# A change to a kernel

A Trainium2 kernel in raw Bass. Each change is traced through the code before it is run; then its result is given, and at the end why.

## The inputs

The reference program's inputs, by name, type and shape:

~~~text
x: float32 [8, 128, 256]
ctx_2048: float32 [8, 128, 256]
mask_BxSxS2_ff0: float32 [8, 128, 128]
mask_BxS2_bk0: bool [8, 128]
g_xattn: float32 [4]
g_ffn: float32 [4]
L0_xattn_ssm_kernel: float32 [16, 256]
L0_xattn_D: float32 [16]
L0_ffn_router_w: float32 [32, 256]
L0_ffn_e_bias: float32 [32]
L0_ffn_W_gate: float32 [32, 256, 128]
L0_ffn_W_up: float32 [32, 256, 128]
L0_ffn_W_down: float32 [32, 128, 256]
L0_ffn_shared_gate: float32 [256, 256]
L0_ffn_shared_up: float32 [256, 256]
L0_ffn_shared_down: float32 [256, 256]
L1_xattn_Wq: float32 [256, 256]
L1_xattn_bq: float32 [256]
L1_xattn_Wkv: float32 [256, 512]
L1_xattn_bkv: float32 [512]
L1_xattn_Wp: float32 [256, 256]
L1_xattn_bp: float32 [256]
L1_ffn_router_w: float32 [16, 256]
L1_ffn_router_bias: float32 [16]
L1_ffn_Wu: float32 [16, 256, 128]
L1_ffn_Wg: float32 [16, 256, 128]
L1_ffn_Wd: float32 [16, 128, 256]
L1_ffn_Su: float32 [1, 256, 256]
L1_ffn_Sg: float32 [1, 256, 256]
L1_ffn_Sd: float32 [1, 256, 256]
L2_xattn_Wq: float32 [256, 256]
L2_xattn_bq: float32 [256]
L2_xattn_Wk: float32 [256, 256]
L2_xattn_bk: float32 [256]
L2_xattn_Wv: float32 [256, 256]
L2_xattn_bv: float32 [256]
L2_ffn_gate_w: float32 [1024, 256]
L2_ffn_gate_b: float32 [1024]
L2_ffn_val_w: float32 [1024, 256]
L2_ffn_val_b: float32 [1024]
L2_ffn_out_w: float32 [256, 1024]
L2_ffn_out_b: float32 [256]
L3_ffn_Wg: float32 [256, 8]
L3_ffn_w1: float32 [8, 256, 1024]
L3_ffn_w2: float32 [8, 1024, 256]
~~~

## The kernel

This version passes the check below. Parts that the changes do not touch are left out, as marked.

~~~python
from contextlib import ExitStack
import concourse.bass as bass
from concourse import mybir
P = 128
NT = 8
T = P * NT
D = 256
DC = D // P
LN_EPS = 1e-5
MAGIC = 12582912.0
F32 = mybir.dt.float32
BF16 = mybir.dt.bfloat16
# ... lines 13 to 17 left out
ARENA = 25 * 1024
class Chain:
    def __init__(self, eng, sem):
        self.eng, self.sem, self.n = eng, sem, 0
# ... lines 22 to 24 left out
    def wait(self):
        self.eng.wait_ge(self.sem, self.n)
# ... lines 27 to 29 left out
def build(nc, A, out):
    ctx = ExitStack()
    sems = {}
    def sem(name):
        if name not in sems:
            sems[name] = ctx.enter_context(nc.semaphore(name))
        return sems[name]
    def sb(name, shape, dt=F32):
        return ctx.enter_context(nc.sbuf_tensor(name, shape, dt))
    with ctx:
        psum = ctx.enter_context(nc.psum_tensor("psum", [P, 8 * 512], F32))
        bank = [psum[:, i * 512:(i + 1) * 512] for i in range(8)]
        x = sb("x", [P, NT, D])
        xn = sb("xn", [P, NT, D])
        xnT = sb("xnT", [P, DC, T])
        ctok = sb("ctok", [P, NT, D])
        cT = sb("cT", [P, DC, T])
# ... lines 47 to 57 left out
        arena = sb("arena", [P, ARENA])
        wring = sb("wring", [P, 10 * 1024])
        class Region:
            def __init__(self, buf, size):
                self.buf, self.at, self.size = buf, 0, size
            def f32(self, *shape):
# ... lines 64 to 66 left out
                v = self.buf[:, self.at:self.at + n]
                self.at += n
                assert self.at <= self.size, self.at
                return shaped(v, shape)
            def bf16(self, *shape):
                n = 1
                for s in shape:
                    n *= s
                words = (n + 1) // 2
                v = self.buf[:, self.at:self.at + words].bitcast(BF16)
                self.at += words
                assert self.at <= self.size, self.at
                return shaped(v, shape)
# ... lines 80 to 125 left out
        def evacuate_T(act, dst, blocks, ready, k):
            for half in range(2):
                for c in range(DC):
                    act.wait_ge(blocks, 4 * k + 2 * half + c + 1)
                    nc.scalar.copy(dst[:, c, half * 512:(half + 1) * 512], bank[2 * half + c][:]).then_inc(ready, 1)
# ... lines 131 to 143 left out
        r = Region(arena, ARENA)
        toep = r.f32(H0, L)
        cTr = r.f32(DC, T)
# ... lines 147 to 150 left out
        z = r.f32(DC, T)
# ... lines 152 to 162 left out
        def l0x_scalar(act):
# ... lines 164 to 168 left out
            def copy_cTr():
                for half in range(2):
                    for c in range(DC):
                        act.wait_ge(sem("cTr_blocks"), 2 * half + c + 1)
                        nc.scalar.copy(cTr[:, c, half * 512:(half + 1) * 512], bank[4 + 2 * half + c]).then_inc(sem("cTr_ready"), 1)
# ... lines 174 to 258 left out
        class Moe:
            BIG = 8192.0
            def __init__(self, name, E, K, C, gate, rows_buf, r, stores, earlier=None):
# ... lines 262 to 268 left out
                self.x_dram = nc.dram_tensor(f"{name}_x_dram", [self.slots + K * T, D], F32)
# ... lines 270 to 290 left out
            def sem(self, what):
                return sem(f"moe_{what}")
            def wait(self, eng, what, n):
                eng.wait_ge(self.sem(what), n + self.before.get(what, 0))
# ... lines 295 to 303 left out
            def constants(self, pool):
                nc.gpsimd.iota(self.code_base[:], pattern=[[-self.C, self.E]], base=int(self.BIG), channel_multiplier=0,
                               allow_small_or_imprecise_dtypes=True).then_inc(self.sem("consts"), 1)
                nc.gpsimd.iota(self.spare[:], pattern=[[P, NT], [T, self.K]], base=self.slots, channel_multiplier=1,
# ... lines 308 to 368 left out
            def rows_scalar(self, act):
                n = 0
                for g0 in range(0, self.blocks, 4):
                    for c in range(DC):
                        self.wait(act, "rowsT_blocks", n + 1)
                        w = min(4, self.blocks - g0) * P
                        nc.scalar.copy(self.rowsT[:, c, g0 * P:g0 * P + w], bank[2 + n % 2][:, 0:w]).then_inc(self.sem("rowsT_ready"), 1)
# ... lines 376 to 406 left out
        class Dense:
# ... lines 408 to 411 left out
            def sem(self, what):
                return sem(f"dense_{what}")
            def wait(self, eng, what, n):
                per_chunk = 4 if what in ("down_done", "x_added") else 2
                eng.wait_ge(self.sem(what), n + per_chunk * self.earlier)
# ... lines 417 to 495 left out
        before = sb("before", [P, P], BF16)
# ... lines 497 to 501 left out
        r = Region(arena, ARENA)
# ... lines 503 to 515 left out
        sh_hid = r.f32(2, T)
# ... lines 517 to 596 left out
        def l0f_scalar(act):
# ... lines 598 to 603 left out
            with act.Fori(0, E0 // RING0) as it:
                for s in range(RING0 + 2):
# ... lines 606 to 611 left out
                    if s >= 2:
                        act.wait_ge(sem("w0_used"), e - 1)
                        nc.scalar.copy(y0[0:C0, bass.ds(e - 2, 1), :].rearrange("p o d -> p (o d)"), bank[2 + s % 2][0:C0, 0:D])\
                          .then_inc(sem("y0_ready"), 1)
                act.wait_ge(sem("y0_ready"), it * RING0 + RING0)
                act.dma_start(moe0.y_dram[bass.ds(it * RING0 * C0, RING0 * C0), :].rearrange("(e c) d -> c e d", c=C0),
                              y0[0:C0, bass.ds(it * RING0, RING0), :]).then_inc(moe0.sem("y_stored"), 16)
        def l0f_vector(dve, seq):
            ln_vector(dve, seq, 1)
            dve.wait_ge(sem("scores0_ready"), 1)
            dve.wait_ge(sem("l0f_small_loaded"), 48)
            seq.mark(nc.vector.memset(gval[:, :, NG0:2 * NG0], NONE))
            seq.mark(nc.vector.memset(mval[:, :, E0:E0 + 8], NONE))
            seq.step(nc.vector.tensor_tensor(biased, scores0, bcast(ebias[:], 1, NT), ALU.add))
            m = biased.rearrange("p t (g m) -> p (t g) m", m=GE)
            hi1, lo1, hi2, lo2, top, mid, low, second = gtmp
            seq.mark(nc.vector.tensor_tensor(hi1, m[:, :, 0], m[:, :, 1], ALU.max))
            seq.mark(nc.vector.tensor_tensor(lo1, m[:, :, 0], m[:, :, 1], ALU.min))
            seq.mark(nc.vector.tensor_tensor(hi2, m[:, :, 2], m[:, :, 3], ALU.max))
            seq.step(nc.vector.tensor_tensor(lo2, m[:, :, 2], m[:, :, 3], ALU.min))
            seq.mark(nc.vector.tensor_tensor(top, hi1, hi2, ALU.max))
            seq.mark(nc.vector.tensor_tensor(mid, hi1, hi2, ALU.min))
            seq.step(nc.vector.tensor_tensor(low, lo1, lo2, ALU.max))
            seq.step(nc.vector.tensor_tensor(second, mid, low, ALU.max))
            seq.step(nc.vector.tensor_tensor(gval[:, :, 0:NG0], top.rearrange("p (t g) -> p t g", t=NT),
                                             second.rearrange("p (t g) -> p t g", t=NT), ALU.add))
            top_mask(seq, gval, gtop, grep, NG0, TOPG, gmask)
            seq.step(nc.vector.tensor_tensor(mval[:, :, 0:E0].rearrange("p t (g m) -> p t g m", m=GE),
                                             biased.rearrange("p t (g m) -> p t g m", m=GE), bcast(gmask, 3, GE), ALU.mult))
            seq.step(nc.vector.tensor_scalar(mval[:, :, 0:E0], mval[:, :, 0:E0], 0.0, None, ALU.add))
            top_mask(seq, mval, mtop, mrep, E0, K0, moe0.sel)
            nc.vector.tensor_copy(moe0.selb, moe0.sel).then_inc(moe0.sem("sel_ready"), 1)
            seq.step(nc.vector.tensor_tensor(moe0.weight, moe0.sel, scores0, ALU.mult))
            seq.step(nc.vector.tensor_reduce(wsum, moe0.weight, AX.X, ALU.add))
            seq.step(nc.vector.tensor_scalar(wsum, wsum, 1e-20, None, ALU.add))
            seq.step(nc.vector.reciprocal(wsum, wsum))
            seq.step(nc.vector.scalar_tensor_tensor(moe0.weight, moe0.weight, 2.5, bcast(wsum, 2, E0), ALU.mult, ALU.mult))
            moe0.slots_vector(dve, seq, bank[5])
            shared0.vector(dve, seq)
            l1x_values_vector(dve, seq)
            seq.step(nc.vector.memset(exp_h, 0.0))
            moe0.wait(dve, "rowsT_ready", (moe0.blocks + 3) // 4 * DC)
            with dve.Fori(0, E0 // RING0) as it:
                def slots(s):
                    nc.vector.tensor_copy(exp_x[:, s % 4], moe0.rowsT[:, :, bass.ds((it * RING0 + s) * C0, C0)]).then_inc(sem("exp_x_ready"), 1)
                slots(0)
                slots(1)
                for s in range(RING0 + 1):
                    e = it * RING0 + s
                    if s + 2 < RING0:
                        slots(s + 2)
                    if s < RING0:
                        dve.wait_ge(sem("silu0_done"), e + 1)
                        if s >= 2:
                            dve.wait_ge(sem("h0_turned"), e - 1)
                        nc.vector.tensor_tensor(exp_h[0:C0, s % 2, :], exp_s[0:C0, s % 2, :], bank[s % 2][0:C0, P:2 * P], ALU.mult)\
                          .then_inc(sem("h0_ready"), 1)
                    if s:
                        dve.wait_ge(sem("h0_turned"), e)
                        if s >= 3:
                            dve.wait_ge(sem("w0_used"), e - 2)
                        nc.vector.tensor_copy(exp_hT[:, (s - 1) % 2, :], bank[4 + (s - 1) % 2][:, 0:C0]).then_inc(sem("hT0_ready"), 1)
            combine0_vector(dve, seq)
        def top_mask(seq, val, top8, rep, n, k, mask):
            for t in range(NT):
                seq.mark(nc.vector.max(top8[:, t, :], val[:, t, 0:n]))
            seq.wait()
            seq.step(nc.vector.memset(top8[:, :, k:8], NONE))
            for t in range(NT):
                seq.mark(nc.vector.match_replace(rep[:, t, :], top8[:, t, :], val[:, t, :], TAKEN))
            seq.wait()
            seq.step(nc.vector.tensor_scalar(mask, rep[:, :, 0:n], TAKEN, None, ALU.is_equal))
        H2, HD2 = 16, 16
        ROWS = 64
        LN255 = 5.541263545158426
        wq2 = sb("wq2", [P, DC, D])
        wkv2 = sb("wkv2", [P, DC, 2 * D])
        wp2 = sb("wp2", [P, DC, D])
        bqk2 = sb("bqk2", [P, 2, D])
        bv2 = sb("bv2", [P, DC])
        bp2 = sb("bp2", [1, D])
        sv2 = sb("sv2", [P, DC])
# ... lines 694 to 700 stand in the diff
        s2 = r.f32(NT * H2)
        is2 = r.f32(NT * H2)
        zs2 = r.f32(H2, NT)
# ... lines 704 to 709 stand in the diff
        vi2 = rv.bf16(DC, T)
        amk2 = rv.f32(NT * H2)
        sk2 = rv.f32(NT * H2)
        isk2 = rv.f32(NT * H2)
        rv = Region(wring, RING0 * 768)
        kf2 = rv.f32(NT, D)
        ka2 = rv.bf16(NT, H2, ROWS)
        overlay = r.at
        qf2 = r.f32(NT, D)
        qa2 = r.bf16(NT, H2, ROWS)
        r = Region(arena, ARENA)
        r.at = overlay
        SLOTS2 = 3
        e2 = r.f32(SLOTS2, T)
        r2 = r.bf16(SLOTS2, T)
        rT2 = r.bf16(SLOTS2, T)
        o2 = r.f32(NT, D)
        oT2 = r.f32(DC, T)
        def bf(i):
            return bank[i].bitcast(BF16)
        GH2 = 512 // (NT * HD2)
        def l1x_sync(sp):
            for dst, src in ((wq2[:], A["l1_wq"].rearrange("(c p) n -> p c n", p=P)),
                             (wkv2[:], A["l1_wkv"].rearrange("(c p) n -> p c n", p=P)),
                             (wp2[:], A["l1_wp"].rearrange("(c p) n -> p c n", p=P)),
                             (bqk2[:, 0, :], A["l1_bq"].rearrange("(o n) -> o n", o=1).to_broadcast([P, D])),
                             (bqk2[:, 1, :], A["l1_bkv"][0:D].rearrange("(o n) -> o n", o=1).to_broadcast([P, D])),
                             (bv2[:], A["l1_bv"]),
                             (bp2[:], A["l1_bp"].rearrange("(o n) -> o n", o=1))):
                sp.dma_start(dst, src).then_inc(sem("l1x_loaded"), 16)
        L1X_LOADS = 16 * 7
        def l1x_gpsimd(pool):
# ... lines 742 to 755 stand in the diff
                for half in range(2):
                    for c in range(DC):
                        last = nc.tensor.matmul(bank[2 * f + half], wkv2[:, c, D + f * P:D + (f + 1) * P],
                                                cT[:, c, half * 512:(half + 1) * 512], start=(c == 0), stop=(c == DC - 1))
                    last.then_inc(sem("v2_done"), 1)
            pe.wait_ge(sem("vf2_ready"), 4)
        def l1x_tensor(pe):
            def project(first, src, w):
                for t in range(NT):
                    for c in range(DC):
                        last = nc.tensor.matmul(bank[first + t // 2][:, t % 2 * D:(t % 2 + 1) * D], src[:, c, t * P:(t + 1) * P],
                                                w[:, c, :], start=(c == 0), stop=(c == DC - 1))
                    if t % 2:
                        last.then_inc(sem("qk2_done"), 1)
            def turn_pairs(src, numbers):
                for n in numbers:
                    if n >= 4:
                        pair_copied(pe, n - 4)
                    for t in range(NT):
                        last = nc.tensor.transpose(bf(4 + n % 4)[:, t * P:(t + 1) * P],
                                                   src[:, t, 2 * (n % 8):2 * (n % 8) + 2, :].rearrange("p a b -> p (a b)"), identb[:])
                    last.then_inc(sem("qkT2_blocks"), 1)
            project(4, cT, wkv2[:, :, 0:D])
            pe.wait_ge(sem("ka2_ready"), 1)
            turn_pairs(ka2, range(4))
            ln_tensor(pe, 2)
            pe.wait_ge(sem("xnT_ready"), 12)
            project(0, xnT, wq2[:])
            turn_pairs(ka2, range(4, H2 // 2))
            pe.wait_ge(sem("qkf2_ready"), 8)
            for t in range(NT):
                for c in range(DC):
                    last = nc.tensor.transpose(bf(t // 4)[:, (t % 4 * DC + c) * P:(t % 4 * DC + c + 1) * P],
                                               vi2[:, c, t * P:(t + 1) * P], identb[:])
                if t % 4 == 3:
                    last.then_inc(sem("v2_blocks"), 1)
            pe.wait_ge(sem("pads2_ready"), 1)
# ... lines 793 to 808 stand in the diff
                if n >= SLOTS2:
                    pe.wait_ge(sem("rT2_ready"), n - SLOTS2 + 1)
                for j in range(NT):
                    last = nc.tensor.transpose(bf(4 + n % SLOTS2)[:, j * P:(j + 1) * P], r2[:, n % SLOTS2, j * P:(j + 1) * P], identb[:])
                last.then_inc(sem("rT2_blocks"), 1)
            def values(n):
                h, t = n // NT, n % NT
                pe.wait_ge(sem("rT2_ready"), n + 1)
                if t == 0 and h % GH2 == 0 and h:
                    pe.wait_ge(sem("o2_ready"), h // GH2)
                for j in range(NT):
                    last = nc.tensor.matmul(bank[7][:, (h % GH2 * NT + t) * HD2:(h % GH2 * NT + t + 1) * HD2], rT2[:, n % SLOTS2, j * P:(j + 1) * P],
                                            v2[:, j, h * HD2:(h + 1) * HD2], start=(j == 0), stop=(j == NT - 1))
                last.then_inc(sem("values2_done"), 1)
            U = H2 * NT
            for n in range(U + 4):
                if n < U:
                    scores(n)
                if 2 <= n < U + 2:
                    turn(n - 2)
                if n >= 4:
                    values(n - 4)
            pe.wait_ge(sem("o2_ready"), H2 // GH2)
            pe.wait_ge(sem("small_consts"), 3)
            transpose_T(pe, o2, sem("oT2_blocks"))
            pe.wait_ge(sem("oT2_ready"), 4)
            for t in range(NT):
                ps = bank[4 + t // 2][:, t % 2 * D:(t % 2 + 1) * D]
                nc.tensor.matmul(ps, ones_row[:], bp2[:], start=True, stop=False)
                for c in range(DC):
                    last = nc.tensor.matmul(ps, oT2[:, c, t * P:(t + 1) * P], wp2[:, c, :], start=False, stop=(c == DC - 1))
                if t % 2:
                    last.then_inc(sem("proj2_done"), 1)
        def l1x_values_scalar(act):
            act.wait_ge(sem("l1x_loaded"), L1X_LOADS)
            for f in range(DC):
                for half in range(2):
                    act.wait_ge(sem("v2_done"), 2 * f + half + 1)
                    nc.scalar.activation(vT2[:, f, half * 512:(half + 1) * 512], bank[2 * f + half], ACT.Identity,
                                         bias=bv2[:, f:f + 1]).then_inc(sem("vf2_ready"), 1)
        def l1x_scalar(act):
            kd = kf2.rearrange("p t (h d) -> p (t h) d", h=H2)
            ka = ka2.rearrange("p t h r -> p (t h) r")
            for i in range(2):
                act.wait_ge(sem("kd2_ready"), i + 1)
# ... lines 854 to 863 stand in the diff
                act.wait_ge(sem("v2_blocks"), b + 1)
                nc.scalar.copy(v2[:, 4 * b:4 * b + 4, :].rearrange("p t d -> p (t d)"), bf(b)).then_inc(sem("v2_ready"), 1)
            copy_pairs(range(H2 // 2, H2))
            def exp(n):
                h, t = n // NT, n % NT
                act.wait_ge(sem("bias2_ready"), n + 1)
                if n >= SLOTS2:
                    act.wait_ge(sem("r2_ready"), n - SLOTS2 + 1)
                nc.scalar.activation(e2[:, n % SLOTS2, :], psum[:, n % 2 * T:(n % 2 + 1) * T], ACT.Exp, bias=bias2[:, n:n + 1],
                                     scale=s2[:, t * H2 + h:t * H2 + h + 1], accum_out=zs2[:, h, t:t + 1]).then_inc(sem("e2_ready"), 1)
            def copy_T(n):
                act.wait_ge(sem("rT2_blocks"), n + 1)
                if n >= SLOTS2:
                    act.wait_ge(sem("values2_done"), n - SLOTS2 + 1)
                nc.scalar.copy(rT2[:, n % SLOTS2, :], bf(4 + n % SLOTS2)).then_inc(sem("rT2_ready"), 1)
            U = H2 * NT
            for n in range(U + 2):
                if n < U:
                    exp(n)
                if n >= 2:
                    copy_T(n - 2)
            for half in range(2):
                for c in range(DC):
                    act.wait_ge(sem("oT2_blocks"), 2 * half + c + 1)
                    nc.scalar.activation(oT2[:, c, half * 512:(half + 1) * 512], bank[2 * half + c], ACT.Copy,
                                         scale=sv2[:, c:c + 1]).then_inc(sem("oT2_ready"), 1)
        def l1x_values_vector(dve, seq):
            dve.wait_ge(sem("vf2_ready"), 4)
            seq.step(nc.vector.tensor_reduce(sv2[:], vT2, AX.X, ALU.max, apply_absolute_value=True))
            seq.step(nc.vector.tensor_scalar(sv2[:], sv2[:], 1.0 / 127.0, 1e-8, ALU.mult, ALU.max))
            seq.step(nc.vector.reciprocal(isv2[:], sv2[:]))
            for c in range(DC):
                seq.mark(nc.vector.tensor_scalar(vT2[:, c, :], vT2[:, c, :], isv2[:, c:c + 1], MAGIC, ALU.mult, ALU.add))
            seq.wait()
            nc.vector.tensor_scalar(vi2, vT2, MAGIC, None, ALU.subtract).then_inc(sem("vi2_ready"), 1)
        def take2(dve, seq, j, dst, first, n, banks=4):
            for b in range(banks):
                dve.wait_ge(sem("qk2_done"), n + b + 1)
                seq.mark(nc.vector.tensor_tensor(dst[:, 2 * b:2 * b + 2, :], bank[first + b].rearrange("p (a d) -> p a d", a=2),
                                                 bcast(bqk2[:, j, :], 1, 2), ALU.add))
            seq.wait()
            nc.vector.engine_nop().then_inc(sem("qkf2_ready"), banks)
        def steps2(seq, src, am, s, inv, scale):
            seq.step(nc.vector.tensor_reduce(am, src.rearrange("p t (h d) -> p (t h) d", h=H2), AX.X, ALU.max, apply_absolute_value=True))
            seq.step(nc.vector.tensor_scalar(s, am, scale / 127.0, 1e-8, ALU.mult, ALU.max))
            seq.step(nc.vector.reciprocal(inv, s))
            if scale != 1.0:
                seq.step(nc.vector.tensor_scalar(inv, inv, scale, None, ALU.mult))
        def times2(src, by):
            v3 = src.rearrange("p t (h d) -> p (t h) d", h=H2)
            return nc.vector.tensor_tensor(v3, v3, bcast(by, 2, HD2), ALU.mult)
        def round2(src):
            flat = src.rearrange("p t d -> p (t d)")
            return nc.vector.tensor_scalar(flat, flat, MAGIC, MAGIC, ALU.add, ALU.subtract)
        def combine0_vector(dve, seq):
            k3 = kf2.rearrange("p t (h d) -> p (t h) d", h=H2)
            ka = ka2.rearrange("p t h r -> p (t h) r")
            def part(i):
                dve.wait_ge(sem("ka2_high"), i + 1)
                dve.wait_ge(sem("kd2_ready"), i + 1)
                return nc.vector.tensor_tensor(k3 if i == 0 else ka[:, :, 2 * HD2:3 * HD2], k3,
                                               ka[:, :, i * HD2:(i + 1) * HD2], ALU.subtract)
            meanwhile = (
                (2, lambda: seq.mark(nc.vector.memset(ka[:, :, 3 * HD2:ROWS], 0.0))),
                (4, lambda: take2(dve, seq, 1, kf2, 4, 0)),
                (8, lambda: steps2(seq, kf2, amk2, sk2, isk2, 1.0)),
                (13, lambda: seq.step(times2(kf2, isk2))),
                (16, lambda: seq.step(round2(kf2))),
                (19, lambda: times2(kf2, sk2).then_inc(sem("kd2_ready"), 1)),
                (24, lambda: part(0).then_inc(sem("kd2_ready"), 1)),
                (29, lambda: part(1).then_inc(sem("ka2_ready"), 1)))
            done = 0
            for n, step in meanwhile:
                moe0.combine_vector(dve, done, n, seq)
                step()
                done = n
            moe0.combine_vector(dve, done, seq=seq)
        def l1x_vector(dve, seq):
            ln_vector(dve, seq, 2)
            for half in range(2):
                four, some = slice(4 * half, 4 * half + 4), slice(4 * half * H2, (4 * half + 4) * H2)
                qf = qf2[:, four, :]
                take2(dve, seq, 0, qf, 2 * half, 4 + 2 * half, 2)
                steps2(seq, qf, am2[:, some], s2[:, some], is2[:, some], HD2 ** -0.5)
                seq.step(times2(qf, is2[:, some]))
                seq.step(round2(qf))
# ... lines 950 to 958 stand in the diff
                seq.step(nc.vector.tensor_reduce(nmax2[:, n:n + 1], psum[:, n % 2 * T:(n % 2 + 1) * T], AX.X, ALU.max, negate=True))
                nc.vector.tensor_scalar(bias2[:, n:n + 1], nmax2[:, n:n + 1], s2[:, t * H2 + h:t * H2 + h + 1], LN255,
                                        ALU.mult, ALU.add).then_inc(sem("bias2_ready"), 1)
            def to_integers(n):
                dve.wait_ge(sem("e2_ready"), n + 1)
                if n >= SLOTS2:
                    dve.wait_ge(sem("rT2_blocks"), n - SLOTS2 + 1)
                nc.vector.tensor_scalar(r2[:, n % SLOTS2, :], e2[:, n % SLOTS2, :], MAGIC, MAGIC, ALU.add, ALU.subtract)\
                  .then_inc(sem("r2_ready"), 1)
            def scale_out(g):
                seq.step(nc.vector.reciprocal(rz2[:, g * GH2:(g + 1) * GH2, :], zs2[:, g * GH2:(g + 1) * GH2, :]))
                dve.wait_ge(sem("values2_done"), GH2 * NT * (g + 1))
                nc.vector.tensor_tensor(
# ... lines 972 to 978 stand in the diff
                if n > 4 and (n - 4) % (GH2 * NT) == 0:
                    scale_out((n - 4) // (GH2 * NT) - 1)
                if n < U:
                    top(n)
                if n:
                    to_integers(n - 1)
            scale_out(H2 // GH2 - 1)
            for b in range(4):
                if b:
                    seq.wait()
                    tile_stats(seq, (2 * b - 2, 2 * b - 1))
                dve.wait_ge(sem("proj2_done"), b + 1)
                seq.mark(nc.vector.scalar_tensor_tensor(x[:, 2 * b:2 * b + 2, :].rearrange("p a d -> p (a d)"), bank[4 + b],
                                                        tg[:, 1:2], x[:, 2 * b:2 * b + 2, :].rearrange("p a d -> p (a d)"),
                                                        ALU.mult, ALU.add))
            seq.wait()
            tile_stats(seq, (NT - 2, NT - 1))
        def small_softmax_vector(dve, seq, n, E, ps, shifted, probs, mx, total):
            dve.wait_ge(sem("router_logits"), n)
            lg = ps[:, 0:NT * E].rearrange("p (t e) -> p t e", t=NT)
            seq.step(nc.vector.tensor_reduce(mx, lg, AX.X, ALU.max))
            nc.vector.tensor_tensor(shifted, lg, bcast(mx, 2, E), ALU.subtract).then_inc(sem("router_shifted"), 1)
            dve.wait_ge(sem("router_exp"), n)
            seq.step(nc.vector.tensor_reduce(total, probs, AX.X, ALU.add))
            seq.step(nc.vector.reciprocal(total, total))
            seq.step(nc.vector.tensor_tensor(probs, probs, bcast(total, 2, E), ALU.mult))
        def small_softmax_scalar(act, n, shifted, probs):
            act.wait_ge(sem("router_shifted"), n)
            nc.scalar.activation(probs, shifted, ACT.Exp).then_inc(sem("router_exp"), 1)
        def router_tensor(pe, E, w, ps):
            for t in range(NT):
                for c in range(DC):
                    last = nc.tensor.matmul(ps[:, t * E:(t + 1) * E], xnT[:, c, t * P:(t + 1) * P], w[:, c, :],
                                            start=(c == 0), stop=(c == DC - 1))
            last.then_inc(sem("router_logits"), 1)
        E3, N3 = 16, 18
        rw3 = sb("rw3", [P, DC, E3])
        rbias3 = sb("rbias3", [P, E3])
        r = Region(arena, ARENA)
        probs3 = r.f32(NT, E3)
        shifted3 = r.f32(NT, E3)
        mx3 = r.f32(NT)
        total3 = r.f32(NT)
        val3 = r.f32(NT, E3 + 8)
        top3 = r.f32(NT, 8)
        rep3 = r.f32(NT, E3 + 8)
        mix3 = r.f32(NT, E3)
        hid3 = r.f32(2, T)
        scr3 = r.f32(2, 512)
        W3 = 10 * 1024 // 768
        w3_at = [(RING0 + s) % W3 for s in range(W3)]
        def w3(m):
            a = w3_at[m % W3] * 768
            return wring[:, a:a + 768]
        def loaded3(pe, m):
            slot = w3_at[m % W3]
            pe.wait_ge(sem(f"ring_loaded{slot}"), 16 * (m // W3 + 1 + (E0 // RING0 if slot < RING0 else 0)))
        def scale3(m, t):
            return mix3[:, t, m:m + 1] if m < E3 else tg[:, 5:6]
        dense3 = Dense("dense3", N3, 5, w3, loaded3, hid3, scr3, scale=scale3, earlier=2, ends=True)
        def l1f_sync(sp):
            sp.dma_start(rw3[:], A["l1_router"].rearrange("(c p) e -> p c e", p=P)).then_inc(sem("l1f_small_loaded"), 16)
            sp.dma_start(rbias3[:], A["l1_rbias"].rearrange("(o n) -> o n", o=1).to_broadcast([P, E3])).then_inc(sem("l1f_small_loaded"), 16)
        def l1f_sync2(sp):
            sp.wait_ge(sem("v2_blocks"), 2)
            for m in range(N3):
                if m == W3 - RING0:
                    sp.wait_ge(sem("qkT2_blocks"), H2 // 2)
                if m >= W3:
                    dense3.wait(sp, "down_done", 4 * (m - W3) + 4)
                sp.dma_start(w3(m), A["l1_experts"][m]).then_inc(sem(f"ring_loaded{w3_at[m % W3]}"), 16)
        def l1f_tensor(pe):
            ln_tensor(pe, 3)
            pe.wait_ge(sem("xnT_ready"), 16)
            pe.wait_ge(sem("l1f_small_loaded"), 32)
            router_tensor(pe, E3, rw3, bank[6])
            dense3.tensor(pe)
            wsum_tensor(pe)
        def l1f_scalar(act):
            ln_scalar(act, 3)
# ... lines 1059 to 1081 left out
        r = Region(arena, ARENA)
        r.at = 19 * 1024
# ... lines 1084 to 1095 left out
        r = Region(arena, ARENA)
        qT4 = r.f32(DC, T)
        kT4 = r.f32(DC, T)
# ... lines 1099 to 1106 left out
        class Attention:
            def __init__(self, name, gate, q, k, v, earlier):
                self.name, self.gate, self.q, self.k, self.v, self.earlier = name, gate, q, k, v, earlier
            def sem(self, what):
                return sem(f"attn_{what}")
            def wait(self, eng, what, n):
                per_run = NT if what in ("p_ready", "out_done") else 2
                eng.wait_ge(self.sem(what), n + per_run * self.earlier)
# ... lines 1115 to 1130 left out
            def scalar(self, act):
# ... lines 1132 to 1135 left out
                for i in range(2):
                    self.wait(act, "p_blocks", i + 1)
                    nc.scalar.copy(pT4[:, 4 * i:4 * i + 4, :].rearrange("p b q -> p (b q)"), bank[6 + i]).then_inc(self.sem("pT_ready"), 1)
# ... lines 1139 to 1163 left out
        def l2x_sync(sp):
            sp.wait_ge(sem("proj2_done"), 4)
            for dst, src in ((mask4, A["mask4"].rearrange("b q k -> q b k")),
# ... lines 1167 to 1169 left out
                sp.dma_start(dst, src).then_inc(sem("l2x_loaded"), 16)
# ... lines 1171 to 1198 left out
        def l2x_scalar(act):
            ln_scalar(act, 4)
            act.wait_ge(sem("l2x_loaded"), L2X_LOADS)
            for j, dst in enumerate((qT4, kT4)):
                for f in range(DC):
                    for half in range(2):
                        act.wait_ge(sem("qk4_done"), 4 * j + 2 * f + half + 1)
                        nc.scalar.activation(dst[:, f, half * 512:(half + 1) * 512], bank[4 * j + 2 * f + half], ACT.Identity,
                                             bias=bqk4[:, j, f:f + 1]).then_inc(sem("qk4_ready"), 1)
            for b in range(4):
                act.wait_ge(sem("v4_done"), b + 1)
                nc.scalar.copy(v4[:, 2 * b:2 * b + 2, :].rearrange("p t d -> p (t d)"), bank[b]).then_inc(sem("v4_ready"), 1)
# ... lines 1211 to 1223 left out
        r = Region(arena, ARENA)
        r.at = 14 * 1024
        wjunk5 = r.f32(NW)
        xq5 = r.bf16(NT, D)
        xqT5 = r.bf16(DC, T)
# ... lines 1229 to 1234 left out
        invT5 = r.bf16(T)
        sx5 = r.f32(2, NT)
        r = Region(arena, 14 * 1024)
        r.at = 10 * 1024
        w5q = r.bf16(3, NW)
        r = Region(arena, 10 * 1024)
# ... lines 1241 to 1301 left out
        def l2f_tensor(pe):
            for n in range(2):
                pe.wait_ge(sem("xq5_ready"), n + 1)
                for t in range(4):
                    for c in range(DC):
                        last = nc.tensor.transpose(bf(n)[:, (c * 4 + t) * P:(c * 4 + t + 1) * P], xq5[:, 4 * n + t, c * P:(c + 1) * P], identb[:])
                last.then_inc(sem("xqT5_blocks"), 1)
            pe.wait_ge(sem("xq5_ready"), 3)
            for t in range(NT):
                last = nc.tensor.transpose(bf(2)[0:2 * ROWS5, t * P:(t + 1) * P], inv5[:, t].rearrange("p j a b -> p (j a b)"), identb[:])
# ... lines 1312 to 1328 left out
            def turn(t):
# ... lines 1330 to 1332 left out
                for c in range(HC):
                    last = nc.tensor.transpose(bf(4 + t % 2)[:, c * P:(c + 1) * P], hq5[:, t % 2, c * P:(c + 1) * P], identb[:])
# ... lines 1335 to 1352 left out
        def l2f_scalar(act):
            ln_scalar(act, 5)
            for n in range(2):
                act.wait_ge(sem("xqT5_blocks"), n + 1)
                nc.scalar.copy(xqT5[:, :, n * 512:(n + 1) * 512], bf(n).rearrange("p (c t) -> p c t", c=DC)).then_inc(sem("xqT5_ready"), 1)
            act.wait_ge(sem("xqT5_blocks"), 3)
            nc.scalar.copy(invT5[0:2 * ROWS5, :], bf(2)[0:2 * ROWS5, :]).then_inc(sem("xqT5_ready"), 1)
            for t in range(NT + 2):
# ... lines 1361 to 1365 left out
                if t >= 2:
# ... lines 1367 to 1369 left out
                    nc.scalar.copy(hqT5[:, t % 2, :], bf(4 + t % 2)).then_inc(sem("hqT5_ready"), 1)
# ... lines 1371 to 1459 left out
        r = Region(arena, ARENA)
# ... lines 1461 to 1483 left out
        def l3f_tensor(pe):
# ... lines 1485 to 1490 left out
            with pe.Fori(0, E7 // 2) as it:
# ... lines 1492 to 1501 left out
                for i in range(2):
                    pe.wait_ge(sem("h7_ready"), (it * 2 + i + 1) * FC7)
                    for j, (lo, n) in enumerate(JT7):
                        if i:
                            pe.wait_ge(sem("y7_ready"), it * 6 + j + 1)
                        for f in range(FC7):
                            last = nc.tensor.matmul(bank[4 + j][0:n, 0:D], h7[:, i, f, lo:lo + n],
# ... lines 1509 to 1520 left out
        def l3f_vector(dve, seq):
# ... lines 1522 to 1529 left out
            with dve.Fori(0, E7 // 2) as it:
                for i in range(2):
                    for j, (lo, n) in enumerate(JT7):
# ... lines 1533 to 1617 left out
def kernel(**inputs):
# ... lines 1619 to 1621 left out
    def tr(name):
        return np.ascontiguousarray(np.asarray(inputs[name]).T)
    def same(name):
        return np.ascontiguousarray(inputs[name])
    def columns(b):
        return np.ascontiguousarray(b.reshape(-1, P).T)
# ... lines 1628 to 1665 left out
~~~

## The check

Each version is built for the chip and then run in the instruction-level simulator with its race detector on. The run must end, and the outputs must be finite and agree with the reference within bounds. A version can fail by a data race, a semaphore race, a deadlock, NaN or inf, wrong values, a read of memory that it has not written, or a refusal by the build. The simulator fills memory that was never written with NaN and refuses most reads of bytes that still belong to an earlier tile.

## Change 1, to the kernel above

~~~diff
--- before.py
+++ after.py
@@ -694,7 +694,6 @@
         isv2 = sb("isv2", [P, DC])
         ones_row = sb("ones_row", [1, P])
         r = Region(arena, ARENA)
-        qT2 = r.bf16(H2 // 2, T)
         kT2 = r.bf16(H2 // 2, T)
         v2 = r.bf16(NT, D)
         am2 = r.f32(NT * H2)
@@ -704,6 +703,8 @@
         rz2 = r.f32(H2, NT)
         nmax2 = r.f32(H2 * NT)
         bias2 = r.f32(H2 * NT)
+        qz2_words = arena[:, r.at:r.at + H2 // 2 * T].rearrange("p (a n) -> p a n", a=2)
+        qz2 = r.bf16(2, H2 // 2, T)
         rv = Region(wring, 10 * 1024)
         rv.at = RING0 * 768
         vT2 = rv.f32(DC, T)
@@ -742,14 +743,14 @@
             nc.gpsimd.memset(ones_row[:], 1.0).then_inc(sem("small_consts"), 1)
             moe0.wait(pool, "added", NT * K0)
             nc.gpsimd.memset(qa2.rearrange("p t h r -> p (t h) r")[:, :, 3 * HD2:ROWS], 0.0).then_inc(sem("pads2_ready"), 1)
-        def copied_by_vector(n):
-            return n > H2 // 2 and n % 2 == 1
+            pool.wait_ge(sem("pads2_ready"), 1)
+            nc.gpsimd.memset(qz2_words[ROWS:P, 0], 0.0).then_inc(sem("qz2_cleared"), 1)
+            nc.gpsimd.memset(qz2_words[0:ROWS, 1], 0.0).then_inc(sem("qz2_cleared"), 1)
+            pool.wait_ge(sem("qz2_cleared"), 2)
         def pair_copied(eng, n):
-            of_vector = sum(copied_by_vector(m) for m in range(n + 1))
-            if copied_by_vector(n):
-                eng.wait_ge(sem("qT2_ready"), of_vector)
-            else:
-                eng.wait_ge(sem("qkT2_ready"), n + 1 - of_vector)
+            eng.wait_ge(sem("qkT2_ready"), n + 1)
+            if n >= H2 // 2:
+                eng.wait_ge(sem("qT2_ready"), n + 1 - H2 // 2)
         def l1x_values_tensor(pe):
             pe.wait_ge(sem("l1x_loaded"), L1X_LOADS)
             for f in range(DC):
@@ -793,16 +794,15 @@
             pe.wait_ge(sem("qa2_ready"), 2)
             turn_pairs(qa2, range(H2 // 2, H2))
             pe.wait_ge(sem("v2_ready"), 2)
-            pair_copied(pe, H2 - 2)
+            pe.wait_ge(sem("qz2_cleared"), 2)
             pair_copied(pe, H2 - 1)
             def scores(n):
                 h, t = n // NT, n % NT
-                lo = ROWS * (h % 2)
                 if n >= 2:
                     pe.wait_ge(sem("e2_ready"), n - 1)
                 for half in range(2):
-                    last = nc.tensor.matmul(bank[2 * (n % 2) + half], qT2[lo:lo + 3 * HD2, h // 2, t * P:(t + 1) * P],
-                                            kT2[lo:lo + 3 * HD2, h // 2, half * 512:(half + 1) * 512], start=True, stop=True)
+                    last = nc.tensor.matmul(bank[2 * (n % 2) + half], qz2[:, h % 2, h // 2, t * P:(t + 1) * P],
+                                            kT2[:, h // 2, half * 512:(half + 1) * 512], start=True, stop=True)
                 last.then_inc(sem("scores2_done"), 1)
             def turn(n):
                 pe.wait_ge(sem("r2_ready"), n + 1)
@@ -854,10 +854,11 @@
                 nc.scalar.copy(ka[:, :, i * HD2:(i + 1) * HD2], kd).then_inc(sem("ka2_high"), 1)
             def copy_pairs(numbers):
                 for n in numbers:
-                    if not copied_by_vector(n):
-                        act.wait_ge(sem("qkT2_blocks"), n + 1)
-                        dst = (kT2 if n < H2 // 2 else qT2)[:, n % 8, :]
-                        nc.scalar.copy(dst, bf(4 + n % 4)).then_inc(sem("qkT2_ready"), 1)
+                    act.wait_ge(sem("qkT2_blocks"), n + 1)
+                    if n < H2 // 2:
+                        nc.scalar.copy(kT2[:, n, :], bf(4 + n % 4)).then_inc(sem("qkT2_ready"), 1)
+                    else:
+                        nc.scalar.copy(qz2[0:ROWS, 0, n % 8, :], bf(4 + n % 4)[0:ROWS]).then_inc(sem("qkT2_ready"), 1)
             ln_scalar(act, 2, lambda: copy_pairs(range(4)))
             copy_pairs(range(4, H2 // 2))
             for b in range(2):
@@ -950,9 +951,9 @@
                 nc.vector.tensor_copy(qa2[:, four, :, 0:3 * HD2].rearrange("p t h (a d) -> p (t h) a d", a=3),
                                       bcast(qf.rearrange("p t (h d) -> p (t h) d", h=H2), 2, 3)).then_inc(sem("qa2_ready"), 1)
             for n in range(H2):
-                if copied_by_vector(n):
+                if n >= H2 // 2:
                     dve.wait_ge(sem("qkT2_blocks"), n + 1)
-                    nc.vector.tensor_copy(qT2[:, n % 8, :], bf(4 + n % 4)).then_inc(sem("qT2_ready"), 1)
+                    nc.vector.tensor_copy(qz2[ROWS:P, 1, n % 8, :], bf(4 + n % 4)[ROWS:P]).then_inc(sem("qT2_ready"), 1)
             def top(n):
                 h, t = n // NT, n % NT
                 dve.wait_ge(sem("scores2_done"), n + 1)
@@ -972,7 +973,7 @@
                     o2.rearrange("p t (h d) -> p h t d", d=HD2)[:, g * GH2:(g + 1) * GH2],
                     bank[7].rearrange("p (h t d) -> p h t d", h=GH2, t=NT),
                     bcast(rz2[:, g * GH2:(g + 1) * GH2, :], 3, HD2), ALU.mult).then_inc(sem("o2_ready"), 1)
-            pair_copied(dve, H2 - 2)
+            pair_copied(dve, H2 - 1)
             dve.wait_ge(sem("vi2_ready"), 1)
             U = H2 * NT
             for n in range(U + 1):
~~~

### Trace

1. Diff, hunk by hunk.
 - Arena head: `qT2` (4096 words) is removed, so `kT2` starts at word 0.
 - `qz2_words` and `qz2 = r.bf16(2, H2 // 2, T)` are added after `bias2`, so `overlay` moves.
 - Pool: a wait on `pads2_ready`, two memsets incrementing a new semaphore `qz2_cleared`, and a wait for 2. `copied_by_vector` goes and `pair_copied` is rewritten.
 - PE: a `qz2_cleared` wait is added and `pair_copied(pe, H2 - 2)` goes. `scores` contracts over 128 partitions of `qz2` and `kT2`.
 - ACT: K pairs go whole to `kT2`; Q pairs send partitions 0:64 to `qz2[.., 0]`.
 - DVE: Q pairs send partitions 64:128 to `qz2[.., 1]`. The later `pair_copied(dve, ...)` takes `H2 - 1`.

2. Space, in 4-byte words. `kT2` is 0..4096 and `v2` 4096..5120. The seven 128-word tables `am2`, `s2`, `is2`, `zs2`, `rz2`, `nmax2`, `bias2` end at 6016. `qz2` holds 2*8*1024 bf16 = 8192 words, 6016..14208, so `overlay` = 14208. `qf2` runs to 16256 and `qa2` to 20352. The second view has `e2` 14208..17280, `r2` ..18816, `rT2` ..20352, `o2` ..22400 and `oT2` ..24448. ARENA is 25600 words, leaving 1152 words or 4608 bytes per partition. The assertion holds. The old layout ended at 20352.

3. Does `qz2_words` name the same bytes as `qz2`? It is `arena[:, r.at:r.at + H2 // 2 * T]`, taken before the allocation: 8192 words from 6016, split into two blocks of 4096. One `qz2` block is 8*1024 bf16 = 4096 words. The views match, and fp32 0.0 is two bf16 zeros.

4. Who writes each quarter of `qz2`? Pool clears `[64:128, 0]` and `[0:64, 1]`. ACT writes `[0:64, 0, n % 8]` for n = 8..15, and DVE writes `[64:128, 1, n % 8]` for the same n. The four quarters are disjoint and complete, so no order is needed between Pool and the copies. PE reads all 128 partitions after `pe.wait_ge(sem("qz2_cleared"), 2)` and `pair_copied(pe, H2 - 1)`. Two increments of 1 meet a wait for 2, so both memsets must have completed.

5. Is the arithmetic still that of the old product? `turn_pairs` transposes `src[:, t, 2p:2p+2, :]`, so head 2p lands on partitions 0..63 and head 2p+1 on 64..127. For h = 5, `qz2[:, 1, 2]` is zero on 0..63 and holds head 5 on 64..127, against `kT2[:, 2]` with heads 4 and 5. Head 4 meets zeros. Rows 48..63 of each head, formerly skipped, are now multiplied. Their Q side comes from the `qa2` memset of `3 * HD2:ROWS`, and their K side from `nc.vector.memset(ka[:, :, 3 * HD2:ROWS], 0.0)`, so they add 0. The K memset precedes `ka2_ready` on DVE with `seq` waits between; the Q memset is covered by `pe.wait_ge(sem("pads2_ready"), 1)`. No unwritten or NaN row enters the contraction.

6. Semaphore counts. ACT now copies every n, so `qkT2_ready` reaches n+1 after pair n. DVE copies n = 8..15, so `qT2_ready` reaches n-7. `pair_copied(n)` waits for exactly those values.
 - n = 4 in `turn_pairs`: pair 0, `qkT2_ready` >= 1.
 - n = 12: pair 8, `qkT2_ready` >= 9 and `qT2_ready` >= 1, so both readers have left bank 4 before PE rewrites it.
 - n = 15: pair 11, 12 and 4.
 - Before `scores`: 16 and 8.
 Each of these semaphores has one incrementing engine, so no different increment can meet a wait. The removed wait on pair H2-2 is covered by the two counts for H2-1.

7. Deadlock? For n = 8, PE needs `qkT2_ready` >= 5. ACT has passed `copy_pairs(range(4, H2 // 2))` by then, because its `v2_blocks` wait comes later and PE issues the value transposes before `turn_pairs(qa2, ...)`. ACT copies the Q pairs after the `v2` copies, and DVE copies them after both `qa2_ready` increments. Neither engine waits for the other between pairs. DVE's `pair_copied(dve, H2 - 1)` waits for ACT pair 15, which needs only `qkT2_blocks` >= 16. PE reaches that from copies 8..11. Pool waits only on its own memsets after `added`. No cycle appears.

8. PSUM: ACT reads `bf(4 + n % 4)[0:ROWS]` while DVE may read `[ROWS:P]` of the same bank. Is that a collision? The Trainium skill's PSUM page makes the unit bank × 32-partition quadrant and reports different quadrants of one bank running clean. ACT uses quadrants 0 and 1, DVE 2 and 3. PE rewrites the bank only after both counts. This closes on the quadrant rule, although the simpler by-bank rule would call it unsafe.

9. Operands. The ACT and DVE copies read bf16 from PSUM, start at partition 0 or 64, and write SBUF on the same partitions. The Pool memsets touch only SBUF. The matmul has a 128x128 stationary and a 512-column moving operand into one bank with `start=True`. All are legal.

10. Overlay reuse. `e2` and `r2` now cover 14208..18816, over `qf2` and the front of `qa2`. ACT's first exp follows its own wait for `qkT2_blocks` >= 16 (pair 15), so PE has finished reading `qa2`; it also follows `bias2_ready`, which DVE raises after its last use of `qf2`. DVE's first `r2` write follows the same block count. Later tenants: `l2x_sync` waits for `proj2_done` 4, by which time `oT2`, now up to 24448, has been read. `hid3` and the router tables over old `kT2` words come after the score matmuls. These close.

11. Earlier tenants. The `qz2` clear covers 6016..14208 after `moe0.wait(pool, "added", NT * K0)`, the gate that already guarded the `qa2` clear. By `added`, layer 0's expert results have been stored, gathered and combined. The riskier move is `kT2` from 4096 to 0: `ka2_ready` is raised at combine step 29, before the final `moe0.combine_vector(dve, done, seq=seq)`, so, if `ln_scalar` calls its lambda early enough, pairs 0..3 could be written to words 0..2048 while combining goes on. Whether a table used by the rest of the combine sits in words 0..2048 depends on arena allocations around lines 503 to 515 and in `Moe`, and on where `ln_scalar` calls its lambda. Those lines are left out. No printed line shows a live table there.

12. Weighing. The riskiest new access is the full-height read of `qz2`, closed by `pe.wait_ge(sem("qz2_cleared"), 2)` with `pair_copied(pe, H2 - 1)`. Counts, zero halves, space and quadrants agree. The residual risks are a data race of a possible early `kT2` write with an unseen layer 0 tenant, and a bank rule stricter than quadrants. The forecast is a pass.

Verdict before the run: it passes the check (chance of passing: 69 in 100).

### Result

The version passed the check. It also gave the right result on a Trainium2 chip.

## Why change 1 passed

A near version failed with a data race:

~~~text
RaceCondition: Serialization hazard (Pool instruction with Q7 core 4 writing SBUF partitions 64-79 then Pool instruction with Q7 core 0 writing SBUF partitions 64-79): the earlier instruction is Pool instruction #118 and engine Pool is only synchronized with Pool instructions through #52 when the current instruction issues; two Q7 cores both reading, or both writing, the same 16 SBUF partitions at the same time can corrupt data and hang the Pool engine (seen on trn2 hardware). Make the Pool engine wait for the earlier instruction's completion before it issues the current one.
Earlier instruction:
[cut]
~~~

From that version to this one:

~~~diff
--- before.py
+++ after.py
@@ -704,4 +704,5 @@
         nmax2 = r.f32(H2 * NT)
         bias2 = r.f32(H2 * NT)
+        qz2_words = arena[:, r.at:r.at + H2 // 2 * T].rearrange("p (a n) -> p a n", a=2)
         qz2 = r.bf16(2, H2 // 2, T)
         rv = Region(wring, 10 * 1024)
@@ -743,6 +744,8 @@
             moe0.wait(pool, "added", NT * K0)
             nc.gpsimd.memset(qa2.rearrange("p t h r -> p (t h) r")[:, :, 3 * HD2:ROWS], 0.0).then_inc(sem("pads2_ready"), 1)
-            nc.gpsimd.memset(qz2[ROWS:P, 0], 0.0).then_inc(sem("qz2_cleared"), 1)
-            nc.gpsimd.memset(qz2[0:ROWS, 1], 0.0).then_inc(sem("qz2_cleared"), 1)
+            pool.wait_ge(sem("pads2_ready"), 1)
+            nc.gpsimd.memset(qz2_words[ROWS:P, 0], 0.0).then_inc(sem("qz2_cleared"), 1)
+            nc.gpsimd.memset(qz2_words[0:ROWS, 1], 0.0).then_inc(sem("qz2_cleared"), 1)
+            pool.wait_ge(sem("qz2_cleared"), 2)
         def pair_copied(eng, n):
             eng.wait_ge(sem("qkT2_ready"), n + 1)
~~~

The easiest break is in `l1x_gpsimd`. The message states the rule: two Q7 cores must not both write, or both read, the same 16 partitions at once, so Pool must wait for the earlier instruction's completion. The skill's GPSIMD page adds that consecutive Pool instructions are no barrier between the cores.

Cores are counted from an operand's start partition. The `qa2` memset spans all partitions from 0, so core 4 writes 64-79. The memset of `[ROWS:P, 0]` starts at 64, so core 0 writes 64-79. Different bytes do not help.

In the near version nothing stood between them. Its message, core 4 then core 0 on 64-79, fits that pair; it is the likely one, since the cut message does not name #118's operand. The memset of `[0:ROWS, 1]` uses only partitions 0-63 and has no core 4.

Here `pool.wait_ge(sem("pads2_ready"), 1)` orders the pair. The two `qz2` memsets share no partitions. `pool.wait_ge(sem("qz2_cleared"), 2)` holds later Pool work behind both; a version with only one of these waits was not run. The kernel before the change had only the full-height `qa2` memset at this spot.

The trace in hindsight. The forecast was right, but no step closed the decisive Pool-against-Pool hazard. Step 4 weighed Pool only against the copies, where it found no order needed, and PE. Step 7 mentions that Pool waits on its own memsets, only as a deadlock check.

Step 7 is false in "ACT has passed `copy_pairs(range(4, H2 // 2))` by then": at n = 8 PE waits for `qkT2_ready` >= 5, so only pairs 0 to 4 need be copied. The no-cycle finding stands.

The layout totals recount correctly, to 24448 of 25600 words. Step 11 rested on left-out lines for the possible early `kT2` write; the pass settles that doubt for the simulator's race detector. Step 8's shared bank also passed the simulator, and the chip run gave the right result.

To carry over. When a change adds Pool memsets that start at a partition other than 0, count the Q7 cores from each operand's start and check that a completion wait separates neighbouring Pool instructions whose different cores touch the same 16 partitions, even at different bytes.
